# A change to a kernel

A Trainium2 kernel in raw Bass. Each change is traced through the code before it is run; then its result is given, and at the end why.

## The inputs

From the reference program:

~~~python
kernel_name = 'mk_vit_tower_d1_tok_img1024_r4_246456'
~~~

The reference program's inputs, by name, type and shape:

~~~text
x: float32 [64, 96, 96, 3]
L0_tok_W_proj: float32 [256, 768]
L0_tok_b_proj: float32 [256]
L0_tok_pos_emb: float32 [36, 256]
L0_attn_Wq: float32 [256, 1024]
L0_attn_Wk: float32 [256, 1024]
L0_attn_Wv: float32 [256, 1024]
L0_attn_Wb: float32 [256, 8]
L0_attn_Wa: float32 [256, 8]
L0_attn_Wo: float32 [1024, 256]
L0_attn_ln1_w: float32 [256]
L0_attn_ln1_b: float32 [256]
L0_attn_ln2_w: float32 [256]
L0_attn_ln2_b: float32 [256]
L0_attn_W1: float32 [256, 1024]
L0_attn_b1: float32 [1024]
L0_attn_W2: float32 [1024, 256]
L0_attn_b2: float32 [256]
L0_ffn_norm_w: float32 [256]
L0_ffn_router_w: float32 [256, 8]
L0_ffn_w1: float32 [8, 256, 512]
L0_ffn_w3: float32 [8, 256, 512]
L0_ffn_w2: float32 [8, 512, 256]
~~~

## The kernel

This version passes the check below. Parts that the changes do not touch are left out, as marked.

~~~python
from contextlib import ExitStack
import concourse.bass as bass
from concourse import mybir
ALU = mybir.AluOpType
ACT = mybir.ActivationFunctionType
F32 = mybir.dt.float32
F16 = mybir.dt.float16
U32 = mybir.dt.uint32
U16 = mybir.dt.uint16
AX_X = mybir.AxisListType.X
IMAGES = 64
SEQ = 36
D = 256
# ... lines 14 to 16 left out
E, FE = 8, 512
# ... lines 18 to 23 left out
KD = D // 128
RU = 6
RT = RU * TPU
# ... lines 27 to 34 left out
WS = 64.0
OS = 16.0
WCOLS = KD * H * DK
WALL = 6 * WCOLS
RP = 512
QK_PIECES, REST_PIECES = 2 * WCOLS // RP, 4 * WCOLS // RP
QS = 256.0
PIECES = 24
EARLY_PIECES = 18
EB = 5
PIECE = 3 * E * KD * FE // PIECES
ONE = 1
DMA_SEMAPHORES = ("gathered", "scattered", "back", "stored", "out_stored", "small_stored", "w_stored", "w_loaded", "x_loaded", "e_loaded", "e_stored", "tables", "w_raw", "n_stored", "h_stored", "n_loaded", "h_loaded", "loaded", "r_loaded")
SEMAPHORES = {
    "grams": """qk_ready qk_act qk_hi qk_lo sq_ready sq_used gram_ready gram_taken logits_ready gates_taken norms_taken
        sums inv masks cleared order built solved mixed w_free stored0 stored1 small_stored loaded w_stored
        r_hi r_lo r_loaded0 r_loaded1""".split(),
    "tokens": """x_loaded0 x_loaded1 x_hi x_lo tok_ready tok_taken var_ready root_ready n_ready nt_ready nt_scaled nt_hi nt_lo
        order w_hi w_lo w_loaded0 w_loaded1""".split(),
    "mix": """w_loaded v_ready v_act v_hi v_lo o_ready o_hi o_lo wo_ready x2_taken h_ready n_ready nt_ready nt_scaled nt_hi nt_lo
        a_ready a_act a_hi a_lo y_ready y_taken order var_ready root_ready made
        e_hi e_lo e_loaded0 e_loaded1 e_loaded2 e_loaded3 e_loaded4 e_stored0 e_stored1 e_stored2 e_stored3 e_stored4 rows_ready n_stored0 n_stored1 h_stored""".split(),
    "weights": "p_loaded p_hi p_lo s_loaded s_hi pos_loaded consts made x0_lo".split(),
}
# ... lines 59 to 65 stand in the diff
    def turn(self, base):
        self.base, self.n = base, 0
    def link(self, ins):
        self.n += 1
        ins.then_inc(self.sem, 1)
        self.engine.wait_ge(self.sem, self.base + self.n)
    def behind(self, ins):
        self.n += 1
        ins.then_inc(self.sem, 1)
        self.engine.wait_ge(self.sem, self.base + self.n - 1)
def settle(engine, sem):
    engine.wait_ge(sem, 0)
def passes(hi_a, lo_a, hi_b, lo_b):
    return [(hi_a, hi_b), (lo_a, hi_b), (hi_a, lo_b)]
def route_constants(nc, pool, m, made):
    nc.gpsimd.memset(m.earlier[:], 1.0).then_inc(made, 1)
    nc.gpsimd.memset(m.all_ones[:], 1.0).then_inc(made, 1)
    nc.gpsimd.memset(m.not_first[:], 1.0).then_inc(made, 1)
    nc.gpsimd.memset(m.ones_row[:], 1.0).then_inc(made, 1)
    exact = dict(allow_small_or_imprecise_dtypes=True)
    nc.gpsimd.iota(m.expert_no[:], [[1, E]], base=0, channel_multiplier=0, **exact).then_inc(made, 1)
    nc.gpsimd.iota(m.by128[:], [[128, IMAGES * SEQ // 128]], base=0, channel_multiplier=0, **exact).then_inc(made, 1)
    nc.gpsimd.iota(m.tile_no[:], [[1, SLOT_TILES]], base=0, channel_multiplier=0, **exact).then_inc(made, 1)
# ... lines 89 to 96 left out
def phase_tokens(nc, m):
    with ExitStack() as own:
        def sb(name, shape, dt):
            return own.enter_context(nc.sbuf_tensor("t_" + name, shape, dt))
        (x_loaded0, x_loaded1, x_hi, x_lo, tok_ready, tok_taken, var_ready, root_ready, n_ready, nt_ready, nt_scaled, nt_hi, nt_lo,
         order, w_hi, w_lo, *w_loaded) = m.sems["tokens"]
        p_loaded, p_hi, p_lo, s_loaded, s_hi, pos_loaded, consts, made, x0_lo = m.sems["weights"]
# ... lines 104 to 118 left out
        def _(sp):
# ... lines 120 to 127 left out
            def bring_w(u):
                if u >= 2:
                    sp.wait_ge(w_lo, u - 1)
                sp.dma_start(piece[u % 2][:], m.wqk_in[u]).then_inc(w_loaded[u % 2], 16)
# ... lines 132 to 134 left out
            for dst, src in m.plain[:2]:
                sp.dma_start(dst, src).then_inc(pos_loaded, 16)
            for src, _, _, stage in small:
                sp.dma_start(stage[:], src).then_inc(s_loaded, 16)
            for dst, src in m.plain[2:]:
                sp.dma_start(dst, src).then_inc(consts, 16)
# ... lines 141 to 143 left out
            for phase in ("grams", "mix", "moe"):
                for name, s in zip(SEMAPHORES[phase], m.sems[phase]):
# ... lines 146 to 152 left out
        def _(act):
            def split_x(u):
# ... lines 155 to 157 left out
                nc.scalar.activation(xh[u % 2][:], xin[u % 2][:], ACT.Copy).then_inc(x_hi, 1)
            def weights(u):
                act.wait_ge(w_loaded[u % 2], 16 * (u // 2 + 1))
                nc.scalar.activation(m.wall_hi[:, u * RP:(u + 1) * RP], piece[u % 2][:], ACT.Copy, scale=WS).then_inc(w_hi, 1)
            def split_nt(u):
                if u == 0:
                    act.wait_ge(consts, 16 * (len(m.plain) - 1))
                    nc.scalar.activation(m.norm_ws[:], m.norm_w[:], ACT.Copy, scale=WS)
                    for k in range(KD):
                        nc.scalar.activation(m.router_w[:, k * E:(k + 1) * E], router[:, k * E:(k + 1) * E], ACT.Copy,
                                             scale=m.norm_w[:, k:k + 1])
# ... lines 169 to 171 left out
                for k in range(KD):
                    last = nc.scalar.activation(nts[u % 2][:, k, :], nt_ps[u % 2][:, k, :], ACT.Identity,
                                                scale=m.ln1[:, 0, k:k + 1], bias=m.ln1[:, 1, k:k + 1])
                last.then_inc(nt_scaled, 1)
                act.wait_ge(nt_scaled, u + 1)
                nc.scalar.activation(m.nt_hi[:, u, :, :], nts[u % 2][:], ACT.Copy).then_inc(nt_hi, 1)
            act.wait_ge(p_loaded, 16)
            nc.scalar.activation(m.wp_hi[:], p_stage[:], ACT.Copy, scale=WS).then_inc(p_hi, 1)
# ... lines 180 to 182 left out
            for _, hi, _, stage in small:
                nc.scalar.activation(hi[:], stage[:], ACT.Copy, scale=WS).then_inc(s_hi, 1)
            weights(0)
            for u in range(UNITS):
# ... lines 187 to 190 left out
                if u + 1 < UNITS:
                    weights(u + 1)
# ... lines 193 to 267 left out
        def _(dve):
            chain = Chain(dve, order)
            chain.turn(0)
            def norms(u):
# ... lines 272 to 274 left out
                nc.vector.scalar_tensor_tensor(m.h[:, u, :], tok_ps[p], 1.0 / WS, m.pos[:], ALU.mult, ALU.add).then_inc(tok_taken, 1)
# ... lines 276 to 293 left out
                if u + 1 < UNITS:
                    weights(u + 1)
# ... lines 296 to 305 left out
            def weights(u):
                dve.wait_ge(w_hi, u + 1)
                nc.vector.scalar_tensor_tensor(m.wall_lo[:, u * RP:(u + 1) * RP], piece[u % 2][:], WS, m.wall_hi[:, u * RP:(u + 1) * RP],
                                               ALU.mult, ALU.subtract).then_inc(w_lo, 1)
            dve.wait_ge(p_hi, 1)
            nc.vector.scalar_tensor_tensor(m.wp_lo[:], p_stage[:], WS, m.wp_hi[:], ALU.mult, ALU.subtract).then_inc(p_lo, 1)
# ... lines 312 to 318 left out
            for _, hi, lo, stage in small:
                nc.vector.scalar_tensor_tensor(lo[:], stage[:], WS, hi[:], ALU.mult, ALU.subtract)
            weights(0)
# ... lines 322 to 325 left out
def phase_attend(nc, m):
    (qk_ready, qk_act, qk_hi, qk_lo, sq_ready, sq_used, gram_ready, gram_taken, logits_ready, gates_taken,
     norms_taken, sums, inv, masks, cleared, order, built, solved, mixed, w_free, stored0, stored1, small_stored, loaded, w_stored, r_hi, r_lo, *r_loaded) = m.sems["grams"]
    (w_loaded, v_ready, v_act, v_hi, v_lo, o_ready, o_hi, o_lo, wo_ready, x2_taken, h_ready, n_ready, nt_ready, nt_scaled, nt_hi, nt_lo,
     a_ready, a_act, a_hi, a_lo, y_ready, y_taken, mix_order, var_ready, root_ready, made, e_hi, e_lo, *e_sems) = m.sems["mix"]
# ... lines 331 to 333 left out
    m.n_loaded, m.n_stored, m.h_stored = m.sems["moe"][-2], n_stored1, h_stored
    m.roots_per_turn = 2
    stored = [stored0, stored1]
    with ExitStack() as own:
        def sb(name, shape, dt):
            return own.enter_context(nc.sbuf_tensor("g_" + name, shape, dt))
# ... lines 340 to 380 left out
        e_raw = [whole(gram)[:, 0:PIECE], whole(gram)[:, PIECE:2 * PIECE]] + [whole(q)[:, 0:PIECE] for q in square]
        early_hi, early_lo = (t[:, 0:4].rearrange("p u k t -> p (u k t)") for t in (m.nt_hi, m.nt_lo))
        v_cols = len(GROUPS) * 1024
        e_half = ([whole(w_out)[:, c * PIECE:(c + 1) * PIECE] for c in range(2)] + [w[:, v_cols:v_cols + PIECE] for w in m.wqk]
                  + [t[:, c * PIECE:(c + 1) * PIECE] for t in (early_hi, early_lo) for c in range(2)]
                  + [m.wp_lo[:, 0:PIECE], whole(gram).bitcast(F16)[:, 4 * PIECE:5 * PIECE]])
        e_high, e_low = e_half[0::2], e_half[1::2]
        EARLY_WIDE = 4
        EARLY_UNITS = EARLY_WIDE * RU_ROWS // UT + 1
        E_UNITS = {5: (0, 5, 6), 6: (6, 11, 13), 7: (13, EARLY_PIECES, EARLY_PIECES)}
# ... lines 391 to 398 left out
        def _(pe):
# ... lines 400 to 438 left out
            def values(u, t0, t1):
                for t in range(t0, t1):
# ... lines 441 to 454 left out
            def mix(u):
                pe.wait_ge(w_loaded, 128 * u + 128)
# ... lines 457 to 570 left out
        def _(act):
            def take(u, h):
# ... lines 573 to 575 left out
                nc.scalar.activation(gsb[h // 4][:, h % 4, :, :].rearrange("p c n -> p (c n)"),
                                     m.ps[:, 4 + h % 2, 0:PAIRS * 72], ACT.Copy).then_inc(gram_taken, 1)
            def head(u, h):
# ... lines 579 to 582 left out
                nc.scalar.activation(qks[p][:], m.ps[:, 2 * p:2 * p + 2, 0:UT], ACT.Silu, scale=1.0 / WS).then_inc(qk_act, 1)
# ... lines 584 to 586 left out
                nc.scalar.activation(m.qk_hi[p][:, 0:2 * UT].rearrange("p (c t) -> p c t", c=2), qks[p][:], ACT.Copy).then_inc(qk_hi, 1)
# ... lines 588 to 594 left out
            def rest(i):
                act.wait_ge(r_loaded[i % 2], 16 * (i // 2 + 1))
                at_col = REST0 + i * RP
                nc.scalar.activation(m.wall_hi[:, at_col:at_col + RP], r_stage[i % 2], ACT.Copy, scale=WS).then_inc(r_hi, 1)
                if 1 <= i < REST_PIECES - 1:
                    bring(i + 1)
            def gates(u):
# ... lines 602 to 604 left out
                nc.scalar.activation(ba_sb[:], m.ps[0:2 * H, 6, 0:UT], ACT.Sigmoid, scale=1.0 / WS).then_inc(gates_taken, 1)
            def values(u, t0, t1):
                for t in range(t0, t1):
# ... lines 608 to 612 left out
                    nc.scalar.activation(vs[half][0:rows, :], m.ps[0:rows, t % BANKS, :], ACT.Silu, scale=1.0 / WS).then_inc(v_act, 1)
# ... lines 614 to 616 left out
                    nc.scalar.activation(v_h[g][0:rows, half * 512:half * 512 + 512], vs[half][0:rows, :], ACT.Copy).then_inc(v_hi, 1)
            def heads(u):
                act.wait_ge(wo_ready, ONE + u)
                for h in range(H):
                    act.wait_ge(o_ready, ONE + u * H + h + 1)
                    nc.scalar.activation(ot_h[:, h, :], m.ps[:, h % BANKS, 0:UT], ACT.Copy, scale=OS / QS).then_inc(o_hi, 1)
            def rows_over(u):
                act.wait_ge(nt_ready, ONE + u + 1)
                act.wait_ge(nt_lo, ONE + u)
                for k in range(KD):
                    last = nc.scalar.activation(nts[:, k, :], nt_ps[:, k, :], ACT.Identity, scale=m.ln2[:, 0, k:k + 1], bias=m.ln2[:, 1, k:k + 1])
# ... lines 628 to 630 left out
                nc.scalar.activation(ht_h[:], nts, ACT.Copy).then_inc(nt_hi, 1)
            def feed(u):
                act.wait_ge(y_ready, ONE + u)
                for f in range(FC):
# ... lines 635 to 638 left out
                    nc.scalar.activation(a_s[f % 2][:], m.ps[:, inner_bank(f), 0:UT], ACT.Gelu, scale=1.0 / WS,
                                         bias=m.b1[:, f:f + 1]).then_inc(a_act, 1)
                    act.wait_ge(a_act, ONE + n + 1)
                    nc.scalar.activation(at_h[:, f, :], a_s[f % 2][:], ACT.Copy).then_inc(a_hi, 1)
# ... lines 643 to 646 left out
            for u in range(UNITS):
# ... lines 648 to 660 left out
                nc.scalar.activation(qn_sb[:], sum_ps, ACT.Copy).then_inc(norms_taken, 1)
# ... lines 662 to 666 left out
            def expert_hi(t):
# ... lines 668 to 670 left out
                if t < 2 * E:
                    for k in range(KD):
                        half = slice(None), slice(k * FE, k * FE + FE)
                        last = nc.scalar.activation(e_high[t % EB][half], e_raw[t % EB][half], ACT.Copy, scale=m.norm_ws[:, k:k + 1])
                else:
                    last = nc.scalar.activation(e_high[t % EB], e_raw[t % EB], ACT.Copy, scale=WS)
# ... lines 677 to 759 left out
        def _(dve):
# ... lines 761 to 770 left out
            def rest(i):
                dve.wait_ge(r_hi, ONE + i + 1)
                at_col = REST0 + i * RP
                nc.vector.scalar_tensor_tensor(m.wall_lo[:, at_col:at_col + RP], r_stage[i % 2], WS, m.wall_hi[:, at_col:at_col + RP],
# ... lines 775 to 878 left out
            def residual(u):
# ... lines 880 to 882 left out
                nc.vector.scalar_tensor_tensor(x2[:], out_ps, 1.0 / (WS * OS), m.n1[:, u, :], ALU.mult, ALU.add).then_inc(x2_taken, 1)
# ... lines 884 to 899 left out
            def rows_done(u):
                dve.wait_ge(h_ready, ONE + 2 * u + 2)
                dve.wait_ge(y_ready, ONE + u + 1)
                nc.vector.scalar_tensor_tensor(m.h[:, u, :], fed_ps, 1.0 / WS, m.h[:, u, :], ALU.mult, ALU.add).then_inc(y_taken, 1)
# ... lines 904 to 925 left out
            def expert_lo(t):
# ... lines 927 to 932 left out
                else:
                    last = nc.vector.scalar_tensor_tensor(e_low[t % EB], e_raw[t % EB], WS, e_high[t % EB], ALU.mult, ALU.subtract)
# ... lines 935 to 976 left out
        def _(sp):
            def store_unit(u):
                sp.wait_ge(gates_taken, ONE + u + 1)
                for c, dst in enumerate([m.beta_d, m.alpha_d]):
                    sp.dma_start(dst[u].rearrange("i h t -> h i t"),
                                 ba_sb[c * H:(c + 1) * H, :].rearrange("h (i t) -> h i t", t=SEQ)).then_inc(small_stored, 16)
                for b in range(2):
                    sp.wait_ge(gram_taken, ONE + u * H + 4 * b + 4)
                    for par in range(2):
                        dst = m.gram_d[u].rearrange("(c par) h s n -> par h s c n", par=2)
                        for hh in range(4):
                            sp.dma_start(dst[par, 4 * b + hh], gsb[b][64 * par:64 * par + SEQ, hh, :, :]).then_inc(stored[b], 16)
# ... lines 989 to 1003 left out
            def load_unit(u):
                sp.wait_ge(o_ready, ONE + H * u)
                for g, (i0, n) in enumerate(GROUPS):
                    for j in range(n):
                        sp.dma_start(m.wbd[g][SEQ * j:SEQ * (j + 1), :, j, :],
                                     m.w_d[u, i0 + j].rearrange("h s n -> s h n")).then_inc(w_loaded, 16)
# ... lines 1010 to 1035 left out
            def expert_in(t):
                if t >= EB:
                    sp.wait_ge(e_lo, ONE + t - EB + 1)
                sp.dma_start(e_raw[t % EB], m.experts[t]).then_inc(e_loaded[t % EB], 16)
            def expert_out(t):
                sp.wait_ge(e_lo, ONE + t + 1)
                sp.dma_start(m.ehi_d[:, t, :], e_high[t % EB]).then_inc(e_stored[t % EB], 16)
                sp.dma_start(m.elo_d[:, t, :], e_low[t % EB]).then_inc(e_stored[t % EB], 16)
# ... lines 1044 to 1046 left out
            for u, (t0, _, t1) in E_UNITS.items():
                for t in range(t0, t1):
                    expert_out(t)
                    if t + EB < EARLY_PIECES:
                        expert_in(t + EB)
                if u + 2 < UNITS:
                    load_unit(u + 2)
                store_rows(u - 2)
            store_rows(UNITS - 2)
            sp.wait_ge(n_stored0, 16 * EARLY_UNITS)
            for w in range(EARLY_WIDE):
                sp.dma_start(spread(m.wide_n[:, w, :]), m.wide_rows(m.n_d)[w]).then_inc(m.n_loaded, 16)
            store_rows(UNITS - 1)
            for p in range(EB):
                sp.wait_ge(e_stored[p], 32 * len(range(p, EARLY_PIECES, EB)))
SLOT_US = 1.9
SOLVE_UNITS = 3
FIRST_CODE = 1024
RMS_EPS = 1e-6
GATE_EPS = 1e-9
SLOT_TILES = (2 * IMAGES * SEQ + E * 127) // 128
ROWS = SLOT_TILES * 128
def phase_moe(nc, m):
    sems = m.sems["moe"]
    with ExitStack() as own:
        def sb(name, shape, dt):
            return own.enter_context(nc.sbuf_tensor("e_" + name, shape, dt))
# ... lines 1074 to 1081 stand in the diff
        wide = [sb(f"wide{i}", [128, TPU * 2 * D], F32) for i in range(2)]
        stage = [w[:, 0:TPU * D].rearrange("p (j d) -> p j d", d=D) for w in wide]
        scratch = [sb(f"scratch{i}", [128, D], F32) for i in range(3)]
        zt = [sb(f"zt{i}", [128, KD, RU_ROWS], F32) for i in range(2)]
        logit, ex = sb("logit", [128, RT, E], F32), sb("ex", [128, RT, E], F32)
        top, index = sb("top", [128, RT, 8], F32), sb("index", [128, RT, 8], U32)
        total, inv, den = sb("total", [128, RT], F32), sb("inv", [128, RT], F32), sb("den", [128, RT], F32)
        score = sb("score", [128, 2, RT], F32)
        pick = sb("pick", [128, RT, 2], F32)
        mask = [sb(f"mask{c}", [128, E, RT], F32) for c in range(2)]
        both = sb("both", [128, E, RT], F32)
        counts, running = sb("counts", [128, E, RT], F32), sb("running", [128, E, RT], F32)
        place, chosen = sb("place", [128, E, RT], F32), sb("chosen", [128, E, RT], F32)
        slot_f, slot_i = sb("slot_f", [128, 2, RT], F32), sb("slot_i", [128, 2, RT], U32)
# ... lines 1096 to 1102 stand in the diff
        table = sb("table", [1, SLOT_TILES], mybir.dt.int32)
        TC = 6
        at_row = [sb(f"at_row{i}", [128, 128, TC], F16) for i in range(2)]
        at_tile = [sb(f"at_tile{i}", [128, SLOT_TILES, TC], F16) for i in range(2)]
        row_tab, tile_tab = sb("row_tab", [128, 128, TC], F16), sb("tile_tab", [128, SLOT_TILES, TC], F16)
        code = sb("code", [128, SLOT_TILES], F16)
        who, empty, goes = sb("who", [128, SLOT_TILES], F32), sb("empty", [128, SLOT_TILES], F32), sb("goes", [128, SLOT_TILES], F32)
        token, target = sb("token", [128, SLOT_TILES], U32), sb("target", [128, SLOT_TILES], U32)
        gate = [sb(f"gate{c}", [128, RT], F32) for c in range(2)]
        raw = sb("raw", [128, 3, PIECE], F32)
        cut = lambda i, n: raw[:].rearrange("p s n -> p (s n)")[:, i:i + n]
        xs = [cut(p * D, D) for p in range(4)]
        xt_h, xt_l = [sb(f"xt_h{p}", [128, D], F16) for p in range(2)], [sb(f"xt_l{p}", [128, D], F16) for p in range(2)]
        si = [cut(4 * D + p * FE, FE) for p in range(2)]
        g = [cut(4 * D + 2 * FE + p * FE, FE) for p in range(2)]
        assert 4 * D + 4 * FE <= 3 * PIECE
        BACKS = 4
        EARLY_WIDE = 4
        assert LATE_PIECES == RU and EARLY_PIECES >= 2 * E
        yb = [w.rearrange("p (j c d) -> p j c d", c=2, d=D) for w in
              [wide[0][:], wide[1][:]] + [cut(i * TPU * 2 * D, TPU * 2 * D)[0:128] for i in range(2)]]
        gt_h, gt_l = sb("gt_h", [128, FE], F16), sb("gt_l", [128, FE], F16)
        ys = [sb(f"ys{p}", [128, D], F32) for p in range(2)]
        Q = SLOT_TILES
        assert Q % 2 == 1
        XT, GT, Y = 4, 5, 6
        log_ps = [m.ps[0:128, 4 + b, 0:TPU * E] for b in range(4)]
        pre_ps, cnt_ps = m.ps[0:128, 5, 0:E * RT], m.ps[0:128, 6, 0:E * RT]
        who_ps = m.ps[:, 7, 0:Q]
        flat = lambda a: a.rearrange("p a b -> p (a b)")
        STEPS = [(c, t) for c in range(2) for t in range(0, RT, TC)]
        total_out = lambda r: m.wide_h if r == LOOPS - 1 else m.wide_n
        zn_rows = m.zn_d.rearrange("(u j p) d -> u p j d", j=TPU, p=128)
        y_rows = m.y_d[0:2 * IMAGES * SEQ, :].rearrange("(u j p c) d -> u p j c d", j=TPU, p=128, c=2)
        per_round = {}
        for sem, count in [(sq_act, RU), (sum_ready, 1), (root_ready, 1), (zn_ready, RU), (zt_ready, RU), (zt_taken, RU),
                           (logit_ready, RU), (logit_out, RU), (shifted, 1), (exp_ready, 1), (picked, 1), (counted, 1),
                           (spread_ready, len(STEPS)), (spread_used, len(STEPS)), (places_ready, 1), (targets_ready, 1), (xt_ready, Q), (xt_hi, Q), (xt_lo, Q),
                           (up1_ready, Q), (up3_ready, Q), (silu_ready, Q), (g_ready, Q), (gt_ready, Q), (gt_hi, Q), (gt_lo, Q),
                           (y_ready, Q), (y_taken, Q), (used, RU), (base_ready, 0)]:
            per_round[sem.name] = (ONE, count)
        for group, count in [(gathered, Q), (scattered, Q), (back, RU), (zn_stored, RU)]:
            for i, sem in enumerate(group):
                per_round[sem.name] = (0, 16 * len(range(i, count, len(group))))
        def since(r):
            return lambda sem: per_round[sem.name][0] + r * per_round[sem.name][1]
        block = own.enter_context(nc.Block())
# ... lines 1150 to 1167 stand in the diff
                        sp.dma_start(spread(m.wide_h[:, w, :]), m.wide_rows(m.h_d)[w]).then_inc(h_loaded, 16)
                for p in range(2):
                    sp.wait_ge(scattered[p], 16 * ((Q + 1 - p) // 2) + stood(scattered[p]))
                for u in range(RU):
                    if u >= BACKS:
                        sp.wait_ge(used, u - BACKS + 1 + stood(used))
                    sp.dma_start(yb[u % BACKS], y_rows[u]).then_inc(back[u % BACKS], 16)
        @block.gpsimd
        def _(pool):
            exact = dict(allow_small_or_imprecise_dtypes=True)
            nc.gpsimd.iota(row_tab[:], [[1, 128], [0, TC]], base=0, channel_multiplier=0, **exact).then_inc(tables, 1)
            nc.gpsimd.iota(tile_tab[:], [[1, Q], [0, TC]], base=0, channel_multiplier=0, **exact).then_inc(tables, 1)
            for r in range(LOOPS):
                stood = since(r)
                pool.wait_ge(sum_ready, 1 + stood(sum_ready))
                nc.gpsimd.tensor_tensor(rms[:], ssv[:], m.minus_half[:, 0:RT], ALU.pow).then_inc(root_ready, 1)
                for b in range(2):
                    pool.wait_ge(zn_stored[b], 16 * RU // 2 + stood(zn_stored[b]))
                pool.wait_ge(places_ready, 1 + stood(places_ready))
                def gather(q):
                    if q >= 4:
                        pool.wait_ge(xt_ready, q - 3 + stood(xt_ready))
                    nc.gpsimd.indirect_dma_start(xs[q % 4][:], None, m.zn_d,
# ... lines 1191 to 1194 left out
                for q in range(Q):
                    if q + 4 < Q:
                        gather(q + 4)
                    pool.wait_ge(y_taken, q + 1 + stood(y_taken))
                    nc.gpsimd.indirect_dma_start(m.y_d, bass.IndirectOffsetOnAxis(ap=target[:, q:q + 1], axis=0),
                                                 ys[q % 2][:], None).then_inc(scattered[q % 2], 16)
                    if r == LOOPS - 1 and q < RU:
                        if q == 0:
                            pool.wait_ge(h_loaded, 16 * RU)
                        nc.gpsimd.tensor_tensor(m.wide_h[:, q, :], m.wide_h[:, q, :], m.wide_n[:, q, :], ALU.add).then_inc(base_ready, 1)
                for p in range(2):
                    pool.wait_ge(scattered[p], 16 * ((Q + 1 - p) // 2) + stood(scattered[p]))
        def expert_loop(engine, body):
            body(0, 0, None, True, True)
            body(1, 1, None, True, True)
            with engine.Fori(1, (Q - 3) // 2) as i:
                body(i * 2, 0, i, True, True)
                body(i * 2 + 1, 1, i, True, True)
            body(Q - 3, 0, (Q - 3) // 2, True, True)
            body(Q - 2, 1, (Q - 3) // 2, False, True)
            body(Q - 1, 0, (Q - 1) // 2, False, False)
        @block.tensor
        def _(pe):
            def turn_over(r, u, b):
                if r >= 1:
                    pe.wait_ge(used, u + 1 + since(r - 1)(used))
                else:
                    pe.wait_ge(n_loaded, 16 * (u + 1) if u >= EARLY_WIDE else 16 * EARLY_WIDE)
                if u >= 2:
                    pe.wait_ge(zt_taken, u - 1 + since(r)(zt_taken))
                for k in range(KD):
                    for j in range(TPU):
                        last = nc.tensor.transpose(m.ps[:, 2 * b + k, j * 128:(j + 1) * 128], m.wide_n[:, u, j * D + k * 128:j * D + (k + 1) * 128],
                                                   m.ident[0:128, 0:128])
                last.then_inc(zt_ready, 1)
            def logits(r, u, b):
                pe.wait_ge(zt_taken, u + (1 + since(r)(zt_taken)))
                if u >= 4:
                    pe.wait_ge(logit_out, u - 3 + since(r)(logit_out))
                for j in range(TPU):
                    for k in range(KD):
                        last = nc.tensor.matmul(log_ps[u % 4][:, j * E:(j + 1) * E], zt[b][:, k, j * 128:(j + 1) * 128],
                                                m.router_w[:, k * E:(k + 1) * E], start=(k == 0), stop=(k == KD - 1))
                last.then_inc(logit_ready, 1)
            def slots(r):
                stood = since(r)
                pe.wait_ge(picked, 1 + stood(picked))
                nc.tensor.matmul(pre_ps, m.earlier[:], flat(both[:]), start=True, stop=True)
                nc.tensor.matmul(cnt_ps, m.all_ones[:], flat(both[:]), start=True, stop=True).then_inc(counted, 1)
                for n, (c, t0) in enumerate(STEPS):
                    pe.wait_ge(spread_ready, n + 1 + stood(spread_ready))
                    for t in range(TC):
                        last = nc.tensor.matmul(who_ps, at_row[n % 2][:, :, t], at_tile[n % 2][:, :, t],
                                                start=(n == 0 and t == 0), stop=(n == len(STEPS) - 1 and t == TC - 1))
                    last.then_inc(spread_used, 1)
            def loop(r):
                stood = since(r)
# ... lines 1252 to 1265 left out
                    for k in range(KD):
                        for x, w in passes(xt_h[p][:, k * 128:(k + 1) * 128], xt_l[p][:, k * 128:(k + 1) * 128], whi, wlo):
                            last = nc.tensor.matmul(m.ps[:, 2 * p + c, :], x, w[:, bass.ds(e * (KD * FE) + k * FE, FE)],
                                                    start=(n == 0), stop=(n == 3 * KD - 1))
                            n += 1
                    last.then_inc((up1_ready, up3_ready)[c], 1)
                def inner_over(q, p):
                    pe.wait_ge(g_ready, q + (1 + stood(g_ready)))
                    pe.wait_ge(gt_hi, q + stood(gt_hi))
                    pe.wait_ge(gt_lo, q + stood(gt_lo))
                    for f in range(FE // 128):
                        last = nc.tensor.transpose(m.ps[:, GT, f * 128:(f + 1) * 128], g[p][:, f * 128:(f + 1) * 128], m.ident[:])
                    last.then_inc(gt_ready, 1)
                def down(q, e):
                    pe.wait_ge(gt_hi, q + (1 + stood(gt_hi)))
                    pe.wait_ge(gt_lo, q + (1 + stood(gt_lo)))
                    pe.wait_ge(y_taken, q + stood(y_taken))
                    n = 0
                    for f in range(FE // 128):
                        for x, w in passes(gt_h[:, f * 128:(f + 1) * 128], gt_l[:, f * 128:(f + 1) * 128], m.e2_hi, m.e2_lo):
                            last = nc.tensor.matmul(m.ps[:, Y, 0:D], x, w[:, bass.ds(e * (FE // 128 * D) + f * D, D)],
                                                    start=(n == 0), stop=(n == 3 * FE // 128 - 1))
                            n += 1
# ... lines 1289 to 1295 stand in the diff
                e0 = expert(0)
                up(0, 0, 0, e0)
                up(0, 0, 1, e0)
                def turn(q, p, e, rows_buf, nth, more_rows, more_up):
                    e_next = expert(q + 1) if more_up else None
                    inner_over(q, p)
                    if more_rows:
                        rows_over(q + 2, rows_buf, nth)
                    if more_up:
                        up(q + 1, 1 - p, 0, e_next)
                        up(q + 1, 1 - p, 1, e_next)
                    down(q, e)
                    return e_next
                assert (Q - 3) % 4 == 0
                with nc.tensor.Fori(0, (Q - 3) // 4) as i:
                    e = expert(i * 4)
                    for r in range(4):
                        e = turn(i * 4 + r, r % 2, e, (r + 2) % 4, i + (r + 2) // 4, True, True)
                e = turn(Q - 3, 0, expert(Q - 3), 2, (Q - 3) // 4, True, True)
                e = turn(Q - 2, 1, e, 0, 0, False, True)
                turn(Q - 1, 0, e, 0, 0, False, False)
            for r in range(LOOPS):
                turn_over(r, 0, 0)
                for u in range(1, RU):
                    turn_over(r, u, u % 2)
                    logits(r, u - 1, (u - 1) % 2)
                logits(r, RU - 1, (RU - 1) % 2)
                slots(r)
                loop(r)
        @block.scalar
        def _(act):
            def turned(r, u):
                act.wait_ge(zt_ready, u + 1 + since(r)(zt_ready))
                if u >= 2:
                    act.wait_ge(logit_ready, u - 1 + since(r)(logit_ready))
                nc.scalar.activation(zt[u % 2][:], m.ps[:, 2 * (u % 2):2 * (u % 2) + 2, 0:RU_ROWS], ACT.Copy).then_inc(zt_taken, 1)
            def logits(r, u):
                act.wait_ge(logit_ready, u + 1 + since(r)(logit_ready))
                nc.scalar.activation(flat(logit[:, u * TPU:(u + 1) * TPU, :]), log_ps[u % 4], ACT.Copy).then_inc(logit_out, 1)
            def squares(r, u):
                if r == 0:
                    act.wait_ge(n_loaded, 16 * (u + 1) if u >= EARLY_WIDE else 16 * EARLY_WIDE)
                if r + u >= 1:
                    act.wait_ge(sq_act, u + since(r)(sq_act))
                for j in range(TPU):
                    last = nc.scalar.activation(scratch[j][:], m.wide_n[:, u, j * D:(j + 1) * D], ACT.Square, accum_out=ss[:, u * TPU + j:u * TPU + j + 1])
                last.then_inc(sq_act, 1)
            def normed(r, u):
                b = u % 2
                if u >= 2:
                    act.wait_ge(zn_stored[b], 16 * (u // 2) + since(r)(zn_stored[b]))
# ... lines 1347 to 1352 stand in the diff
                    act.wait_ge(xt_ready, q + (1 + stood(xt_ready)))
                    nc.scalar.activation(xt_h[p][:], m.ps[:, XT, 0:D], ACT.Copy).then_inc(xt_hi, 1)
                def gated(q, p):
                    act.wait_ge(up1_ready, q + (1 + stood(up1_ready)))
                    nc.scalar.activation(si[p][:], m.ps[:, 2 * p, :], ACT.Silu, scale=1.0 / WS).then_inc(silu_ready, 1)
                def body(q, p, i, more_rows, more_up):
                    act.wait_ge(gt_ready, q + (1 + stood(gt_ready)))
                    act.wait_ge(y_ready, q + stood(y_ready))
                    nc.scalar.activation(gt_h[:], m.ps[:, GT, :], ACT.Copy).then_inc(gt_hi, 1)
                    if more_rows:
                        act.wait_ge(up3_ready, q + (1 + stood(up3_ready)))
                        rows_in(q + 2, p)
                    if more_up:
                        gated(q + 1, 1 - p)
                rows_in(0, 0)
# ... lines 1368 to 1395 stand in the diff
            for u in range(RU):
                act.wait_ge(used, u + 1 + since(LOOPS - 1)(used))
                act.dma_start(m.out[u], m.wide_h[:, u, :]).then_inc(out_stored, 16)
            act.wait_ge(out_stored, 16 * RU)
        @block.vector
        def _(dve):
            chain = Chain(dve, order)
            chain.turn(ONE)
            def combine(r, u):
                b, z = u % BACKS, total_out(r)
                dve.wait_ge(back[b], 16 * (u // BACKS + 1) + since(r)(back[b]))
                for c in range(2):
                    for j in range(TPU):
                        row = z[:, u, j * D:(j + 1) * D]
                        ins = nc.vector.scalar_tensor_tensor(row, yb[b][:, j, c, :], gate[c][:, u * TPU + j:u * TPU + j + 1], row, ALU.mult, ALU.add)
                    if c == 0:
                        chain.link(ins)
                    else:
                        ins.then_inc(used, 1)
            def best(r, u):
                dve.wait_ge(logit_out, u + 1 + since(r)(logit_out))
                for t in range(u * TPU, (u + 1) * TPU):
                    ins = nc.vector.max(top[:, t, :], logit[:, t, :])
# ... lines 1419 to 1422 left out
            def later_squares(r):
                dve.wait_ge(sq_act, RU + since(r)(sq_act))
                nc.vector.tensor_scalar(ssv[:], ss[:], 1.0 / D, RMS_EPS, ALU.mult, ALU.add).then_inc(sum_ready, 1)
            def route(r):
                stood = since(r)
# ... lines 1428 to 1454 left out
                for n, (c, t0) in enumerate(STEPS):
                    if n >= 2:
                        dve.wait_ge(spread_used, n - 1 + stood(spread_used))
                    eight = lambda t: t[:, c, t0:t0 + TC].unsqueeze(1)
                    if r == 0 and n == 0:
                        dve.wait_ge(tables, 2)
# ... lines 1461 to 1483 left out
            def gates(r):
                stood = since(r)
# ... lines 1486 to 1496 left out
            def loop(r):
                stood = since(r)
                def rows_in(q, p):
                    dve.wait_ge(xt_hi, q + (1 + stood(xt_hi)))
                    nc.vector.tensor_tensor(xt_l[p][:], m.ps[:, XT, 0:D], xt_h[p][:], ALU.subtract).then_inc(xt_lo, 1)
                def gated(q, p):
                    dve.wait_ge(silu_ready, q + (1 + stood(silu_ready)))
                    dve.wait_ge(up3_ready, q + (1 + stood(up3_ready)))
                    nc.vector.scalar_tensor_tensor(g[p][:], m.ps[:, 2 * p + 1, :], 1.0 / WS, si[p][:], ALU.mult, ALU.mult).then_inc(g_ready, 1)
                def body(q, p, i, more_rows, more_up):
                    dve.wait_ge(gt_hi, q + (1 + stood(gt_hi)))
                    nc.vector.tensor_tensor(gt_l[:], m.ps[:, GT, :], gt_h[:], ALU.subtract).then_inc(gt_lo, 1)
                    if more_rows:
                        rows_in(q + 2, p)
                    if more_up:
                        gated(q + 1, 1 - p)
                    if i is not None:
                        dve.wait_ge(scattered[p], i * 16 + stood(scattered[p]))
                    dve.wait_ge(y_ready, q + (1 + stood(y_ready)))
                    nc.vector.tensor_scalar(ys[p][:], m.ps[:, Y, 0:D], 1.0 / WS, None, ALU.mult).then_inc(y_taken, 1)
                rows_in(0, 0)
                rows_in(1, 1)
                gates(r)
                gated(0, 0)
                expert_loop(nc.vector, body)
            for r in range(LOOPS):
# ... lines 1523 to 1529 stand in the diff
                        ins = best(r, u)
                else:
                    for u in range(RU):
                        combine(r - 1, u)
                        if u >= 2:
                            best(r, u - 2)
                    later_squares(r)
                    for u in range(RU - 2, RU):
                        ins = best(r, u)
                chain.link(ins)
                route(r)
                loop(r)
            dve.wait_ge(base_ready, RU + ONE)
            for u in range(RU):
                combine(LOOPS - 1, u)
            dve.wait_ge(used, RU + since(LOOPS - 1)(used))
class Memory:
    pass
def build(nc, a, out):
    ctx = ExitStack()
    with ctx:
        m = Memory()
        m.out = out
        def sb(name, shape, dt):
            return ctx.enter_context(nc.sbuf_tensor(name, shape, dt))
        m.x = a["x"]
        m.sems = {k: [ctx.enter_context(nc.semaphore(f"{k}_{n}")) for n in names] for k, names in SEMAPHORES.items()}
# ... lines 1557 to 1560 left out
        m.wide_h, m.wide_n = h_all[:, 0:RU, :], n1_all[:, 0:RU, :]
# ... lines 1562 to 1581 left out
        m.experts = a["experts"]
        m.ehi_d, m.elo_d = (dram(n, (128, PIECES, PIECE), F16) for n in ("ehi_d", "elo_d"))
        with ExitStack() as att:
            def sa(name, shape, dt):
                return att.enter_context(nc.sbuf_tensor(name, shape, dt))
# ... lines 1587 to 1609 left out
        with ExitStack() as moe:
            def sm(name, shape, dt):
                return moe.enter_context(nc.sbuf_tensor(name, shape, dt))
            m.zn_d, m.y_d = dram("zn_d", (IMAGES * SEQ, D), F32), dram("y_d", (2 * IMAGES * SEQ + ROWS, D), F32)
            m.experts_hi, m.experts_lo = (sm("experts_" + n, [128, PIECES, PIECE], F16) for n in ("hi", "lo"))
            halves = [w.rearrange("p t n -> p (t n)") for w in (m.experts_hi, m.experts_lo)]
# ... lines 1616 to 1618 left out
def kernel(x, L0_tok_W_proj, L0_tok_b_proj, L0_tok_pos_emb, L0_attn_Wq, L0_attn_Wk, L0_attn_Wv, L0_attn_Wb, L0_attn_Wa,
# ... lines 1620 to 1630 left out
    def experts(w):
# ... lines 1632 to 1638 left out
    arrays = {
# ... lines 1640 to 1648 left out
        "experts": np.ascontiguousarray(np.concatenate([experts(w) for w in (L0_ffn_w1, L0_ffn_w3, L0_ffn_w2)], axis=1).reshape(
            128, PIECES, PIECE).transpose(1, 0, 2)),
# ... lines 1651 to 1655 left out
    out = nc.dram_tensor("out_dram", (RU, 128, TPU * D), F32, kind="ExternalOutput").ap()
# ... lines 1657 to 1659 left out
    return y.reshape(RU, 128, TPU, D).transpose(0, 2, 1, 3).reshape(IMAGES, SEQ, D)
~~~

## The check

Each version is built for the chip and then run in the instruction-level simulator with its race detector on. The run must end, and the outputs must be finite and agree with the reference within bounds. A version can fail by a data race, a semaphore race, a deadlock, NaN or inf, wrong values, a read of memory that it has not written, or a refusal by the build. The simulator fills memory that was never written with NaN and refuses most reads of bytes that still belong to an earlier tile. The race detector takes semaphore waits and drains, with what follows from them, as order. Queue order serves between TensorE's matmuls and transposes, except in the row-tile case below; on another engine it does not order a compute instruction's write after an earlier compute instruction's read, whatever the distance. It also counts as data races, when nothing orders them, two engines on one PSUM bank and 32-partition quadrant, reads included; two matmuls from different row tiles of one tiling mode into one bank and quadrant; and two Pool instructions in which different Q7 cores both read or both write the same 16 partitions, the cores being counted from each operand's start partition. A wait on an engine's compute instruction covers its earlier compute instructions. Most reads of SBUF or PSUM bytes last written under another tensor's name are refused, padding included.

## Change 1, to the kernel above

~~~diff
--- before.py
+++ after.py
@@ -59,7 +59,7 @@
 SEMAPHORES["moe"] = """sq_act sum_ready root_ready zn_ready zt_ready zt_taken logit_ready logit_out shifted exp_ready
         order picked counted spread_ready spread_used places_ready targets_ready gathered0 gathered1 gathered2 gathered3 xt_ready xt_hi
         xt_lo up1_ready up3_ready silu_ready g_ready gt_ready gt_hi gt_lo y_ready y_taken scattered0 scattered1 back0 back1 back2 back3
-        used stored0 stored1 base_ready out_stored w_loaded tables w_hi w_lo w_raw0 w_raw1 w_raw2 n_loaded h_loaded""".split()
+        used stored0 stored1 base_ready out_stored w_loaded tables w_hi w_lo w_raw0 w_raw1 w_raw2 w_raw3 w_raw4 w_raw5 n_loaded h_loaded""".split()
 class Chain:
     def __init__(self, engine, sem):
         self.engine, self.sem, self.base, self.n = engine, sem, 0, 0
@@ -1074,8 +1074,7 @@
         (sq_act, sum_ready, root_ready, zn_ready, zt_ready, zt_taken, logit_ready, logit_out, shifted, exp_ready, order, picked, counted,
          spread_ready, spread_used, places_ready, targets_ready, gathered0, gathered1, gathered2, gathered3, xt_ready, xt_hi, xt_lo,
          up1_ready, up3_ready, silu_ready, g_ready, gt_ready, gt_hi, gt_lo, y_ready, y_taken, scattered0, scattered1,
-         back0, back1, back2, back3, used, stored0, stored1, base_ready, out_stored, w_loaded, tables, w_hi, w_lo, w_raw0, w_raw1, w_raw2, n_loaded, h_loaded) = sems
-        w_raw = [w_raw0, w_raw1, w_raw2]
+         back0, back1, back2, back3, used, stored0, stored1, base_ready, out_stored, w_loaded, tables, w_hi, w_lo, *w_raw, n_loaded, h_loaded) = sems
         gathered, scattered, zn_stored = [gathered0, gathered1, gathered2, gathered3], [scattered0, scattered1], [stored0, stored1]
         back = [back0, back1, back2, back3]
         ss, ssv, rms = sb("ss", [128, RT], F32), sb("ssv", [128, RT], F32), sb("rms", [128, RT], F32)
@@ -1096,7 +1095,8 @@
         part_i, row_f, tile_f = sb("part_i", [128, 2, RT], U32), sb("row_f", [128, 2, RT], F16), sb("tile_f", [128, 2, RT], F16)
         TPE = IMAGES * SEQ // 128
         LATE_PIECES = PIECES - EARLY_PIECES
-        PARTS = [(0, EARLY_PIECES // 2), (EARLY_PIECES // 2, EARLY_PIECES)]
+        lows = m.experts_lo[:].rearrange("p t n -> p (t n)").bitcast(F32)
+        raw_piece = lambda i: lows[:, i * PIECE:(i + 1) * PIECE]
         more = sb("more", [128, E, TPE], F32)
         tiles, upto, before = sb("tiles", [128, E], F32), sb("upto", [128, E], F32), sb("before", [128, E], F32)
         past, tab = sb("past", [1, SLOT_TILES, E], F32), sb("tab", [1, SLOT_TILES], F32)
@@ -1150,18 +1150,22 @@
         @block.sync
         def _(sp):
             spread = lambda t: t.rearrange("p (j d) -> p j d", d=D)
+            def bring_raw(i):
+                sp.dma_start(raw_piece(i), m.experts[EARLY_PIECES + i]).then_inc(w_raw[i], 16)
+            for i in range(3):
+                bring_raw(i)
             sp.wait_ge(m.n_stored, 16 * 2)
             for w in range(EARLY_WIDE, RU):
                 sp.dma_start(spread(m.wide_n[:, w, :]), m.wide_rows(m.n_d)[w]).then_inc(n_loaded, 16)
-            for i in range(LATE_PIECES):
-                if i >= 3:
-                    sp.wait_ge(w_lo, ONE + i - 2)
-                sp.dma_start(raw[:, i % 3, :], m.experts[EARLY_PIECES + i]).then_inc(w_raw[i % 3], 16)
+            for i in range(3, LATE_PIECES):
+                bring_raw(i)
+            for src, dst, (t0, t1) in ((m.ehi_d, m.experts_hi, (0, EARLY_PIECES // 2)), (m.ehi_d, m.experts_hi, (EARLY_PIECES // 2, EARLY_PIECES)),
+                                       (m.elo_d, m.experts_lo, (2 * LATE_PIECES, EARLY_PIECES)), (m.elo_d, m.experts_lo, (0, 2 * LATE_PIECES))):
+                if t0 == 0 and dst is m.experts_lo:
+                    sp.wait_ge(w_lo, ONE + LATE_PIECES)
+                sp.dma_start(dst[:, t0:t1, :], src[:, t0:t1, :]).then_inc(w_loaded, 16)
             for r in range(LOOPS):
                 stood = since(r)
-                for u in range(RU):
-                    sp.wait_ge(zn_ready, u + 1 + stood(zn_ready))
-                    sp.dma_start(zn_rows[u], stage[u % 2]).then_inc(zn_stored[u % 2], 16)
                 if r == 0:
                     sp.wait_ge(m.h_stored, 16 * UNITS)
                     for w in range(RU):
@@ -1289,7 +1293,7 @@
                     last.then_inc(y_ready, 1)
                 pe.wait_ge(places_ready, 1 + stood(places_ready))
                 if r == 0:
-                    pe.wait_ge(w_loaded, 16 * 2 * len(PARTS))
+                    pe.wait_ge(w_loaded, 16 * 4)
                     pe.wait_ge(w_lo, ONE + LATE_PIECES)
                 for q in range(2):
                     rows_over(q, q, 0)
@@ -1347,6 +1351,9 @@
                 for j in range(TPU):
                     last = nc.scalar.activation(stage[b][:, j, :], m.wide_n[:, u, j * D:(j + 1) * D], ACT.Copy, scale=rms[:, u * TPU + j:u * TPU + j + 1])
                 last.then_inc(zn_ready, 1)
+            def rows_out(r, u):
+                act.wait_ge(zn_ready, u + 1 + since(r)(zn_ready))
+                act.dma_start(zn_rows[u], stage[u % 2]).then_inc(zn_stored[u % 2], 16)
             def loop(r):
                 stood = since(r)
                 def rows_in(q, p):
@@ -1368,28 +1375,24 @@
                 rows_in(1, 1)
                 gated(0, 0)
                 expert_loop(nc.scalar, body)
-            def weights(c):
-                t0, t1 = PARTS[c]
-                act.dma_start(m.experts_hi[:, t0:t1, :], m.ehi_d[:, t0:t1, :]).then_inc(w_loaded, 16)
-                act.dma_start(m.experts_lo[:, t0:t1, :], m.elo_d[:, t0:t1, :]).then_inc(w_loaded, 16)
             def late_piece(i):
-                act.wait_ge(w_raw[i % 3], 16 * (i // 3 + 1))
-                nc.scalar.activation(m.experts_hi[:, EARLY_PIECES + i, :], raw[:, i % 3, :], ACT.Copy, scale=WS).then_inc(w_hi, 1)
-            weights(0)
+                act.wait_ge(w_raw[i], 16)
+                nc.scalar.activation(m.experts_hi[:, EARLY_PIECES + i, :], raw_piece(i), ACT.Copy, scale=WS).then_inc(w_hi, 1)
             for r in range(LOOPS):
                 for u in range(RU):
                     turned(r, u)
                     if u >= 1:
                         logits(r, u - 1)
                     if r == 0:
-                        if u == 0:
-                            weights(1)
                         late_piece(u)
                     squares(r, u)
                 logits(r, RU - 1)
                 act.wait_ge(root_ready, 1 + since(r)(root_ready))
                 for u in range(RU):
                     normed(r, u)
+                    if u >= 1:
+                        rows_out(r, u - 1)
+                rows_out(r, RU - 1)
                 act.wait_ge(shifted, 1 + since(r)(shifted))
                 nc.scalar.activation(ex[:], ex[:], ACT.Exp).then_inc(exp_ready, 1)
                 loop(r)
@@ -1523,7 +1526,7 @@
                 if r == 0:
                     for u in range(RU):
                         dve.wait_ge(w_hi, ONE + u + 1)
-                        nc.vector.scalar_tensor_tensor(m.experts_lo[:, EARLY_PIECES + u, :], raw[:, u % 3, :], WS, m.experts_hi[:, EARLY_PIECES + u, :],
+                        nc.vector.scalar_tensor_tensor(m.experts_lo[:, EARLY_PIECES + u, :], raw_piece(u), WS, m.experts_hi[:, EARLY_PIECES + u, :],
                                                        ALU.mult, ALU.subtract).then_inc(w_lo, 1)
                         if u == RU - 1:
                             later_squares(r)
~~~

### Trace

1. Hunks in order.
 - `SEMAPHORES["moe"]` gains `w_raw3 w_raw4 w_raw5`, before `n_loaded h_loaded`.
 - The unpacking becomes `w_hi, w_lo, *w_raw, n_loaded, h_loaded`.
 - `PARTS` goes. `lows` views `m.experts_lo` as F32, and `raw_piece(i)` is a slice of it.
 - SP brings three raw pieces at once, then the n loads, three more raw pieces, and four expert loads on `w_loaded`. It drops the `zn_rows` stores.
 - PE waits `16 * 4` on `w_loaded`.
 - ACT gains `rows_out`, loses `weights`, and reads `raw_piece(i)` in `late_piece`.
 - DVE reads `raw_piece(u)` instead of `raw[:, u % 3, :]`.

2. Names and counts. Could the starred unpacking shift a semaphore? After `w_lo` come six `w_raw` names, then the two fixed ones, so `w_raw` has length 6. `m.sems["moe"][-2]` in `phase_attend` is still `n_loaded`. The printed lists give 29 grams, 18 tokens, 42 mix, 9 weights and 56 moe, which is 154. The Trainium skill's overview gives 256 per NeuronCore. The handling of names after `for name, s in zip(...)` is left out; `"w_raw"` is in `DMA_SEMAPHORES`, and the new names differ only by digit from names already handled.

3. Geometry of the view. `PIECE = 3*8*2*512/24 = 1024`. `experts_lo` is [128, 24, 1024] F16, flat 24576 F16 or 12288 F32 columns. `raw_piece(i)` covers F32 columns 1024i to 1024i+1023, which are F16 pieces 2i and 2i+1.
 - i=0 covers pieces 0 and 1; i=2 covers 4 and 5; i=5 covers 10 and 11.
 - The results go to piece `EARLY_PIECES + i`, 18 to 23.
 So no `late_piece` output or DVE output touches any raw piece. The view is of the same tensor, so the bytes keep the name `experts_lo`. A bitcast of a flattened view also occurs in `whole(gram).bitcast(F16)`; here the last dim is even.

4. Do the early-load DMAs overwrite a raw piece still being read? The loop's order is hi (0,9), hi (9,18), lo (12,18), lo (0,12). The third starts at `2 * LATE_PIECES` = 12, beyond raw piece 5. The fourth meets `if t0 == 0 and dst is m.experts_lo`, so SP waits `w_lo` for `ONE + 6` = 7. DVE's sixth `w_lo` increment reaches 7, and each DVE op waited `w_hi` at `ONE + u + 1`, after ACT's read of that piece. Both readers of all six pieces are therefore finished: `sp.wait_ge(w_lo, ONE + LATE_PIECES)` closes it. The hi loads miss ACT's pieces 18 to 23.

5. Raw arrival. Each `w_raw[i]` receives exactly one DMA of 16, and ACT waits 16. This satisfies the skill's DMA rule that only the full increment means the data landed, with no two transfers sharing a semaphore. DVE sees the bytes through ACT's wait and `w_hi`.

6. PE's use. Four DMAs add 64 to `w_loaded`; PE waits 64, the total, and also `w_lo` at 7. Pieces 0 to 17 of both tensors and the late six are then complete.

7. Writes at phase start over memory of the attention phase. `bring_raw(0..2)` writes lo pieces 0 to 5 before the `n_stored` wait. Could an attention DMA still be reading there? The removed `weights(0)` wrote hi and lo pieces 0 to 8 at the phase start with no wait, so these bytes already had a writer that early. Issue moves from ACT to SP, which itself waited every `e_stored` just before. For i=3..5, pieces 6 to 11 follow the `n_stored` wait; the old `weights(1)` covered 9 to 11 after `turned(0, 0)`, which needs `n_loaded` 64, but not the last stores either. The final stores' source lines are left out. The code puts `m.h` rows and the wide buffers in `h_all` and `n1_all`, live through both phases, so no printed line shows a conflict.

8. Deadlock through SP's new wait. SP stops at `w_lo` 7 before loading h. To get there ACT needs `late_piece(0..5)`, whose inputs are all issued earlier on SP, and `turned(0, u)`, which needs PE and `n_loaded`. Loads w=4,5 are also issued before the wait. `h_loaded` is needed only by Pool at `r == LOOPS - 1`, inside the expert loop, after `w_lo`. No cycle forms. ACT's logits and PE's `logit_out` waits are as before.

9. `rows_out` on ACT, r=0. The order is normed 0, normed 1, out 0, normed 2, out 1, normed 3, and so on to normed 5, out 4, out 5.
 - out 0 waits `zn_ready` 0+1+1 = 2, which normed 0 takes from 1 to 2.
 - normed 2 waits `zn_stored[0]` 16, issued by out 0 in front of it.
 - normed 4 waits 32: out 0 and out 2 are both issued, and out 4 is not, so the value cannot be met by the wrong transfer.
 - normed 5 waits `zn_stored[1]` 32, from out 1 and out 3.
 Pool then waits 48 on each. For r=1 the bases are 48 and 1+6, with the same pattern. The wait before each DMA orders it after ACT's own writes, so queue order is not relied on.

10. What did SP's lost `zn_ready` waits protect? Two things follow SP's position.
 - `yb[0]` and `yb[1]` alias `stage`. SP writes them after waiting all of `scattered`; Pool scattered only after its `zn_stored` waits of 48 per slot. The store reads are finished first.
 - The `m.wide_h` loads now come earlier in round 0. SP still waits `h_stored` at `16 * UNITS`, covering the reading stores and the DRAM writes of `h_d`; no printed moe access of `wide_h` precedes Pool's `h_loaded` wait.
 In later rounds `normed` writes `stage` after `root_ready`, which follows DVE's combines through `sum_ready`, and those waited the `back` DMAs. The `zn_d` rewrite likewise follows the preceding round's gathers.

11. `raw` itself. It no longer receives expert pieces. Its parts are written by gathers (`xs`), ACT (`si`), DVE (`g`) and the `back` DMAs (`yb[2]`, `yb[3]`) before their readers. No leftover reader of late pieces in `raw` appears; `PARTS` has no remaining printed use.

12. Weighing. No fault found. The riskiest access is the lo (0,12) DMA over the raw pieces, closed by `sp.wait_ge(w_lo, ONE + LATE_PIECES)`; next is the `stage` reuse, closed by Pool's `zn_stored` waits. Remaining doubt lies in left-out lines on attention memory. The forecast is a pass.

Verdict before the run: it passes the check (chance of passing: 90 in 100).

### Result

The version failed with a semaphore race.

~~~text
SemaphoreRace: PE (I-11875) waits for semaphore $252 moe_n_loaded >= 80, which can be met by SP (I-11077) (incremented it to 80) and also by SP (I-11078) (incremented it to 96): on hardware the wait may pass after either.
~~~

## Trying a fix

The message says that PE's wait for `n_loaded >= 80` can also be met by the increment that ends at 96. Four early loads give 64; w=4 and w=5 then add 16 each, with no wait between them. `turn_over(0, 4)` asks for `16 * (u + 1)` = 80, which increments of w=5 on some engines can help fill. Before the change, both loads stood in front of every raw piece on SP. PE's `zt_taken` wait at u=4 needs `turned(0, 2)`, behind `late_piece(1)`, whose full `w_raw` count followed both loads in every ring. Moving `for i in range(3)` with `bring_raw(i)` ahead of the loads removed that order. The repair counts both loads: waiting for 96 keeps the early raw pieces. `squares` has the same partial count, still ordered by `late_piece(4)`, and is mended too.

~~~diff
--- before.py
+++ after.py
@@ -1224,5 +1224,5 @@
                     pe.wait_ge(used, u + 1 + since(r - 1)(used))
                 else:
-                    pe.wait_ge(n_loaded, 16 * (u + 1) if u >= EARLY_WIDE else 16 * EARLY_WIDE)
+                    pe.wait_ge(n_loaded, 16 * RU if u >= EARLY_WIDE else 16 * EARLY_WIDE)
                 if u >= 2:
                     pe.wait_ge(zt_taken, u - 1 + since(r)(zt_taken))
@@ -1339,5 +1339,5 @@
             def squares(r, u):
                 if r == 0:
-                    act.wait_ge(n_loaded, 16 * (u + 1) if u >= EARLY_WIDE else 16 * EARLY_WIDE)
+                    act.wait_ge(n_loaded, 16 * RU if u >= EARLY_WIDE else 16 * EARLY_WIDE)
                 if r + u >= 1:
                     act.wait_ge(sq_act, u + since(r)(sq_act))
~~~

`16 * RU` is 96, the final total of `n_loaded`, so no uncounted increment remains for the late waits. The waits for 64 keep their order from the attention phase. SP issues w=4 and w=5 after `n_stored` alone, needing nothing from PE or ACT in this phase, so no deadlock forms. The remaining risk is a hidden second fault: the expert loads are issued earlier over memory whose former users stand in left-out lines. Chance of passing: 83 in 100.

The patched version passed the check.

The passing run confirms that 96 ends the race; the patched version was not run on a chip. It cures the fault and gives up PE starting u=4 before w=5 lands. No run tested the `squares` line alone.

"PE's `zt_taken` wait at u=4" stands after the `n_loaded` wait; the one in front is in `logits(0, 2)`. "the expert loads are issued earlier" is false of hi pieces 0 to 8 and of the low loads that fill lo pieces 0 to 11, now issued later; it holds of the raw pieces.

## Why change 1 failed

The deciding rule, for a semaphore that DMAs raise, is that an increment which a wait does not count is safe only when the waiting engine already knew that it had landed or that the count was reached, or when it is ordered after the wait or after the increments that the wait counts. It comes from how the check judges a wait for at least a count. The increments of w=5 are none of these: no earlier wait proves that they have landed, nothing makes them come after PE's wait for 80, and across the DMA engines nothing orders them after those of w=4.

What protected the line before was that both increments had already landed when PE got there. PE's `logits(0, 2)`, which comes before `turn_over(0, 4)`, waits for `turned(0, 2)`, and ACT runs that after its waits on raw pieces 0 and 1, then issued behind both loads.

A chip can be harmed (not run). The Trainium skill's DMA page says two in-flight DMAs on one semaphore can fill the count early, so w=4 may be read before it has landed.

The trace in hindsight. Step 7 took from `n_loaded` only the 64, and no step visited the 80 in `pe.wait_ge(n_loaded, 16 * (u + 1) if u >= EARLY_WIDE else 16 * EARLY_WIDE)`. Step 1 recorded the new order, three raw pieces and then the n loads. Step 5 cited the very rule about transfers sharing a semaphore, but applied it only to `w_raw[i]`. Step 8 used `n_loaded` for deadlock alone: it checked that loads w=4 and w=5 are issued, and not that increments of both can fill a wait for 80.

The unchecked assumption was that an unedited wait keeps its protection when DMAs move around it. Following PE back from `turn_over(0, 4)` to the raw pieces that ACT had waited for would have shown that they are now issued before w=4.

Step 12's claim of no fault falls with it. The recounted numbers in step 2 (154 semaphores) and step 9 (`zn_stored`) hold.

To carry over. When a change reorders DMAs on one queue, recheck every partial-count wait on a semaphore shared by several of them: find what ordered the uncounted increments after the wait or after the counted ones, or which earlier wait proved that all of them had landed, and whether that order still holds.
